# A change to a kernel

A Trainium2 kernel in raw Bass. Each change is traced through the code before it is run; then its result is given, and at the end why.

## The kernel

This version passes the check below.

~~~python
from contextlib import ExitStack
import numpy as np
import concourse.bass as bass
from concourse import mybir
F32 = mybir.dt.float32
BF16 = mybir.dt.bfloat16
I32 = mybir.dt.int32
U32 = mybir.dt.uint32
ALU = mybir.AluOpType
ACT = mybir.ActivationFunctionType
P = 128
NF = 16
E = 256
HALVES = E // P
NL = 3
GROUPS = 4
GR = P // GROUPS
NSETS = NF // 2 + 1
SET = NF * P
DVE_SETS = 6
PROD_RING = 3
NGRP = (NSETS + 1) // 2
BANK = 512
TQ = 4
TF = NF * HALVES // TQ
PIECES = 2
PO = NF // PIECES
NTT = 2 * PIECES
NACC = 2 * NF
JUNK = 4
def build(nc, tables, ids, w0t, w12t, bias0, bias12, dense, w1, b1, w2, b2, w3,
          identity, sel_out, y_out):
    NB = ids.shape[1] // NF
    TURNS = NB // 2
    H1, H2 = w1.shape[1], w2.shape[1]
    M1, M2 = H1 // P, H2 // P
    MB = M1 + M2
    ND = dense.shape[2]
    KH = NL * NF + ND
    NQ = NB * P // BANK
    QB = BANK // P
    with ExitStack() as ctx:
        def sb(name, shape, dt=F32):
            return ctx.enter_context(nc.sbuf_tensor(name, shape, dt))
        def ps(name, shape):
            return ctx.enter_context(nc.psum_tensor(name, shape, F32))
        def sem(name):
            return ctx.enter_context(nc.semaphore(name))
        x_rows = sb("x_rows", [P, 2, NF, E])
        xt = sb("xt", [P, 2, HALVES, NF, P])
        sq = sb("sq", [P, HALVES, NF, P])
        prod = sb("prod", [P, PROD_RING, HALVES, NF, P])
        prod7 = sb("prod7", [P, HALVES, NF, P])
        prod8 = sb("prod8", [P, HALVES, NF // 2, P])
        relu0 = sb("relu0", [P, 2, 2 * BANK])
        y_sb = sb("y_sb", [P, 2, 2, NF, NF])
        outer = sb("outer", [P, PIECES, PO, NF, NF])
        junk = sb("junk", [P, JUNK, NF * NF], BF16)
        z_cur = sb("z_cur", [P, 2, NL, NF])
        z_all = sb("z_all", [P, NB, KH])
        ids_sb = sb("ids_sb", [P, NB * NF], I32)
        ids_cur = sb("ids_cur", [P, 2, NF], U32)
        w0_sb = sb("w0_sb", [P, HALVES, GR])
        w12_sb = sb("w12_sb", [P, HALVES, 2 * NF])
        bias0_sb = sb("bias0_sb", [P, 1])
        bias12_sb = sb("bias12_sb", [P, 2, NF])
        ident = sb("ident", [P, P])
        sel = sb("sel", [P, 2, NF])
        w1_sb = sb("w1_sb", [KH, H1])
        b1_sb = sb("b1_sb", [P, M1])
        w2_sb = sb("w2_sb", [P, M1, H2])
        b2_sb = sb("b2_sb", [P, M2])
        w3_sb = sb("w3_sb", [P, M2])
        y_row = sb("y_row", [1, NB * P])
        feat = prod[0:KH, 0, 0, :, :].rearrange("p f s -> p (f s)")
        h1 = x_rows[:, :, 0:M1 * BANK // E, :].rearrange("p h f e -> p h (f e)").rearrange(
            "p h (m c) -> p h m c", m=M1)
        h2 = prod7[:, :, :, :].rearrange("p h f s -> p h (f s)")[:, :, 0:M2 * BANK].rearrange(
            "p h (m c) -> p h m c", m=M2)
        z_ps = ps("z_ps", [P, 2, 2 * BANK])
        t_ps = ps("t_ps", [P, TF, P])
        z0_ps = ps("z0_ps", [P, BANK])
        y_ps = ps("y_ps", [P, NF, 2 * NF])
        setup_loaded = sem("setup_loaded")
        zeroed = sem("zeroed")
        ids_loaded = sem("ids_loaded")
        mlp_loaded = sem("mlp_loaded")
        ids_copied = sem("ids_copied")
        gathered = [sem("gathered_even"), sem("gathered_odd")]
        batches_free = sem("batches_free")
        xpose_ready = sem("xpose_ready")
        xpose_moved = sem("xpose_moved")
        dve_prod = sem("dve_prod")
        pool_prod = sem("pool_prod")
        set_done = sem("set_done")
        relu_done = sem("relu_done")
        pairs_summed = sem("pairs_summed")
        z0_moved = sem("z0_moved")
        y_ready = sem("y_ready")
        y_moved = sem("y_moved")
        outer_done = sem("outer_done")
        acc_done = sem("acc_done")
        z_stored = sem("z_stored")
        feat_ps_ready = sem("feat_ps_ready")
        feat_ready = sem("feat_ready")
        h_ready = sem("h_ready")
        h_act_done = sem("h_act_done")
        h_dve_done = sem("h_dve_done")
        out_ready = sem("out_ready")
        out_copied = sem("out_copied")
        stored = sem("stored")
        SETUP_LOADS = 5 + GROUPS
        MLP_LOADS = 6
        GATHER = 16 * NF
        block = ctx.enter_context(nc.Block())
        def done_sets(b, k):
            return NSETS * b + k + 1
        @block.sync
        def _(sp):
            sp.dma_start(ids_sb[:, :], ids).then_inc(ids_loaded, 16)
            sp.dma_start(ident[:, :], identity).then_inc(setup_loaded, 16)
            sp.dma_start(w12_sb[:, :, :], w12t.rearrange("(h p) o -> p h o", p=P)).then_inc(setup_loaded, 16)
            sp.dma_start(sel[:, :, :], sel_out).then_inc(setup_loaded, 16)
            sp.dma_start(bias12_sb[:, :, :].rearrange("p l o -> p (l o)"),
                         bias12.to_broadcast([P, 2 * NF])).then_inc(setup_loaded, 16)
            sp.wait_ge(zeroed, 2)
            sp.dma_start(w0_sb[:, :, 0:NF], w0t.rearrange("(h p) o -> p h o", p=P)).then_inc(setup_loaded, 16)
            for j in range(GROUPS):
                sp.dma_start(bias0_sb[j * GR:j * GR + NF, :], bias0).then_inc(setup_loaded, 16)
            sp.dma_start(z_all[:, :, NL * NF:KH], dense).then_inc(mlp_loaded, 16)
            sp.dma_start(w1_sb[:, :], w1).then_inc(mlp_loaded, 16)
            sp.dma_start(b1_sb[:, :], b1).then_inc(mlp_loaded, 16)
            sp.dma_start(w2_sb[:, :, :], w2.rearrange("(m p) n -> p m n", p=P)).then_inc(mlp_loaded, 16)
            sp.dma_start(b2_sb[:, :], b2).then_inc(mlp_loaded, 16)
            sp.dma_start(w3_sb[:, :], w3).then_inc(mlp_loaded, 16)
            sp.wait_ge(out_copied, NQ)
            sp.dma_start(y_out, y_row[:, :]).then_inc(stored, 16)
            sp.wait_ge(stored, 16)
        @block.gpsimd
        def _(pool):
            def gather(b, turn, par, first):
                if not first:
                    pool.wait_ge(gathered[par], GATHER * turn)
                pool.tensor_copy(ids_cur[:, par, :], ids_sb[:, bass.ds(NF * b, NF)]).then_inc(ids_copied, 1)
                if not first:
                    pool.wait_ge(xpose_ready, TQ * (b - 1))
                pool.wait_ge(ids_copied, b + 1)
                pool.sem_inc(batches_free, 1)
                for f in range(NF):
                    pool.indirect_dma_start(
                        out=x_rows[:, par, f, :], out_offset=None, in_=tables[f],
                        in_offset=bass.IndirectOffsetOnAxis(ap=ids_cur[:, par, f:f + 1], axis=0),
                    ).then_inc(gathered[par], 16)
            def products(b, par, first):
                pool.wait_ge(xpose_moved, 2 * TQ * (b + 1))
                if not first:
                    pool.wait_ge(set_done, done_sets(b - 1, 7))
                d = 7
                pool.tensor_tensor(prod7[:, :, 0:NF - d, :], xt[:, par, :, 0:NF - d, :],
                                   xt[:, par, :, d:NF, :], ALU.mult).then_inc(pool_prod, 1)
                pool.tensor_tensor(prod7[:, :, NF - d:NF, :], xt[:, par, :, NF - d:NF, :],
                                   xt[:, par, :, 0:d, :], ALU.mult).then_inc(pool_prod, 1)
                if not first:
                    pool.wait_ge(set_done, done_sets(b - 1, 8))
                d = NF // 2
                pool.tensor_tensor(prod8[:, :, :, :], xt[:, par, :, 0:d, :],
                                   xt[:, par, :, d:NF, :], ALU.mult).then_inc(pool_prod, 1)
            pool.wait_ge(ids_loaded, 16)
            gather(0, 0, 0, True)
            gather(1, 0, 1, True)
            products(0, 0, True)
            gather(2, 1, 0, False)
            products(1, 1, False)
            gather(3, 1, 1, False)
            with pool.Fori(1, TURNS - 1) as turn:
                for par in range(2):
                    products(2 * turn + par, par, False)
                    gather(2 * turn + par + 2, turn + 1, par, False)
            for par in range(2):
                products(NB - 2 + par, par, False)
        @block.scalar
        def _(act):
            act.wait_ge(setup_loaded, 16 * SETUP_LOADS)
            def move_xt(b, par, q, first):
                half, f0 = q // 2, (q % 2) * TF
                act.wait_ge(xpose_ready, TQ * b + q + 1)
                if not first and q == 0:
                    act.wait_ge(dve_prod, 2 * DVE_SETS * (b - 1))
                    act.wait_ge(pool_prod, 3 * (b - 1))
                    act.wait_ge(y_ready, b - 1)
                act.activation(xt[:, par, half, f0:f0 + TF, :], t_ps[:, :, :], ACT.Copy).then_inc(xpose_moved, 1)
                if not (isinstance(b, int) and b == 0) and q == 0:
                    act.wait_ge(set_done, done_sets(b - 1, 0))
                act.activation(sq[:, half, f0:f0 + TF, :], t_ps[:, :, :], ACT.Square).then_inc(xpose_moved, 1)
            def relu_group(b, par, g, early):
                act.wait_ge(set_done, done_sets(b, min(2 * g + 1, NSETS - 1)))
                if not early:
                    act.wait_ge(pairs_summed, NGRP * b + g - 1)
                ring = (NGRP * par + g) % 2
                n = 2 * BANK if 2 * g + 1 < NSETS else BANK // 2
                act.activation(relu0[:, ring, 0:n], z_ps[:, ring, 0:n], ACT.Relu,
                               bias=bias0_sb[:, :]).then_inc(relu_done, 1)
            def move_y(b, par, first):
                act.wait_ge(y_ready, b + 1)
                if not first:
                    act.wait_ge(outer_done, NTT * (b - 1))
                act.activation(y_sb[:, par, :, :, :].rearrange("p l o f -> p (l o) f"),
                               y_ps[:, :, :].rearrange("p f c -> p c f"), ACT.Copy).then_inc(y_moved, 1)
            def sum_piece(b, par, layer, piece, early):
                act.wait_ge(outer_done, NTT * b + PIECES * (layer - 1) + piece + 1)
                for i in range(PO):
                    o = PO * piece + i
                    if not (early and layer == 1 and o < JUNK):
                        act.wait_ge(acc_done, NACC * b + NF * (layer - 1) + o - JUNK + 1)
                    act.activation(junk[:, o % JUNK, :], outer[:, piece, i, :, :].rearrange("p f g -> p (f g)"),
                                   ACT.Relu, bias=bias12_sb[:, layer - 1, o:o + 1],
                                   accum_out=z_cur[:, par, layer, o:o + 1]).then_inc(acc_done, 1)
            def batch(b, par, first, early, last):
                late = not first
                if late:
                    relu_group(b - 1, 1 - par, NGRP - 1, False)
                move_y(b, par, early)
                if not last:
                    move_xt(b + 1, 1 - par, 0, first)
                relu_group(b, par, 0, first)
                if late:
                    sum_piece(b - 1, 1 - par, 1, 0, early)
                if not last:
                    move_xt(b + 1, 1 - par, 1, first)
                if late:
                    sum_piece(b - 1, 1 - par, 1, 1, early)
                relu_group(b, par, 1, first)
                if not last:
                    move_xt(b + 1, 1 - par, 2, first)
                if late:
                    sum_piece(b - 1, 1 - par, 2, 0, early)
                relu_group(b, par, 2, False)
                if late:
                    sum_piece(b - 1, 1 - par, 2, 1, early)
                if not last:
                    move_xt(b + 1, 1 - par, 3, first)
                relu_group(b, par, 3, False)
            for q in range(TQ):
                move_xt(0, 0, q, True)
            batch(0, 0, True, True, False)
            batch(1, 1, False, True, False)
            with act.Fori(1, TURNS - 1) as turn:
                for par in range(2):
                    batch(2 * turn + par, par, False, False, False)
            batch(NB - 2, 0, False, False, False)
            batch(NB - 1, 1, False, False, True)
            relu_group(NB - 1, 1, NGRP - 1, False)
            for layer in (1, 2):
                for piece in range(PIECES):
                    sum_piece(NB - 1, 1, layer, piece, False)
            act.wait_ge(mlp_loaded, 16 * MLP_LOADS)
            for q in range(NQ):
                for m in range(MB):
                    n = q * MB + m
                    if n % 2 == 0:
                        act.wait_ge(h_ready, n + 1)
                        bank = z_ps[:, (n % 4) // 2, (n % 2) * BANK:(n % 2 + 1) * BANK]
                        if m < M1:
                            act.activation(h1[:, q % 2, m, :], bank, ACT.Relu,
                                           bias=b1_sb[:, m:m + 1]).then_inc(h_act_done, 1)
                        else:
                            act.activation(h2[:, q % 2, m - M1, :], bank, ACT.Relu,
                                           bias=b2_sb[:, m - M1:m - M1 + 1]).then_inc(h_act_done, 1)
        @block.vector
        def _(dve):
            dve.memset(w0_sb[:, :, :], 0.0).then_inc(zeroed, 1)
            dve.memset(bias0_sb[:, :], 0.0).then_inc(zeroed, 1)
            def products(b, par, d, first):
                ring = (d - 1) % PROD_RING
                if d == 1:
                    dve.wait_ge(xpose_moved, 2 * TQ * (b + 1))
                if d > PROD_RING:
                    dve.wait_ge(set_done, done_sets(b, d - PROD_RING))
                elif not first:
                    dve.wait_ge(set_done, done_sets(b - 1, d + DVE_SETS - PROD_RING))
                dve.tensor_tensor(prod[:, ring, :, 0:NF - d, :], xt[:, par, :, 0:NF - d, :],
                                  xt[:, par, :, d:NF, :], ALU.mult).then_inc(dve_prod, 1)
                dve.tensor_tensor(prod[:, ring, :, NF - d:NF, :], xt[:, par, :, NF - d:NF, :],
                                  xt[:, par, :, 0:d, :], ALU.mult).then_inc(dve_prod, 1)
            def outer_piece(b, par, layer, piece, early):
                if layer == 1 and piece == 0:
                    dve.wait_ge(pairs_summed, NGRP * (b + 1))
                    dve.tensor_copy(z_cur[:, par, 0, :], z0_ps[:, 0:NF]).then_inc(z0_moved, 1)
                    dve.wait_ge(z0_moved, b + 1)
                    dve.wait_ge(y_moved, b + 1)
                elif layer == 2 and piece == 0:
                    dve.wait_ge(acc_done, NACC * b + NF)
                if not (early and layer == 1):
                    dve.wait_ge(acc_done, NACC * b + NF * (layer - 1) + PO * (piece - 1))
                z = z_cur[:, par, layer - 1, :]
                y = y_sb[:, par, layer - 1, piece * PO:(piece + 1) * PO, :].rearrange("p o f -> p (o f)")
                dve.tensor_tensor(outer[:, piece, :, :, :].rearrange("p o f g -> p (o f) g"),
                                  y.unsqueeze(2).to_broadcast([P, PO * NF, NF]),
                                  z.unsqueeze(1).to_broadcast([P, PO * NF, NF]), ALU.mult).then_inc(outer_done, 1)
            def keep(b, par):
                dve.wait_ge(acc_done, NACC * (b + 1))
                dve.tensor_copy(z_all[:, bass.ds(b, 1), 0:NL * NF],
                                z_cur[:, par, :, :].rearrange("p l o -> p (l o)").unsqueeze(1)
                                ).then_inc(z_stored, 1)
            def batch(b, par, first, early):
                late = not first
                products(b, par, 1, first)
                if late:
                    outer_piece(b - 1, 1 - par, 1, 0, early)
                products(b, par, 2, first)
                if late:
                    outer_piece(b - 1, 1 - par, 1, 1, early)
                products(b, par, 3, first)
                products(b, par, 4, first)
                if late:
                    outer_piece(b - 1, 1 - par, 2, 0, early)
                products(b, par, 5, first)
                if late:
                    outer_piece(b - 1, 1 - par, 2, 1, early)
                products(b, par, 6, first)
                if late:
                    keep(b - 1, 1 - par)
            batch(0, 0, True, True)
            batch(1, 1, False, True)
            with dve.Fori(1, TURNS) as turn:
                for par in range(2):
                    batch(2 * turn + par, par, False, False)
            for layer in (1, 2):
                for piece in range(PIECES):
                    outer_piece(NB - 1, 1, layer, piece, False)
            keep(NB - 1, 1)
            for q in range(NQ):
                dve.wait_ge(feat_ps_ready, q + 1)
                dve.tensor_copy(feat[:, q * BANK:(q + 1) * BANK],
                                t_ps[0:KH, (q % 2) * QB:(q % 2 + 1) * QB, :].rearrange("p b s -> p (b s)")
                                ).then_inc(feat_ready, 1)
            dve.wait_ge(mlp_loaded, 16 * MLP_LOADS)
            for q in range(NQ):
                for m in range(MB):
                    n = q * MB + m
                    if n % 2:
                        dve.wait_ge(h_ready, n + 1)
                        bank = z_ps[:, (n % 4) // 2, (n % 2) * BANK:(n % 2 + 1) * BANK]
                        dst, bia = ((h1[:, q % 2, m, :], b1_sb[:, m:m + 1]) if m < M1 else
                                    (h2[:, q % 2, m - M1, :], b2_sb[:, m - M1:m - M1 + 1]))
                        dve.tensor_scalar(dst, bank, bia, 0.0, ALU.add, ALU.max).then_inc(h_dve_done, 1)
                dve.wait_ge(out_ready, q + 1)
                dve.tensor_copy(y_row[0:1, q * BANK:(q + 1) * BANK],
                                z0_ps[0:1, :] if q % 2 else y_ps[0:1, :, :].rearrange("p f c -> p (f c)")
                                ).then_inc(out_copied, 1)
        @block.tensor
        def _(pe):
            pe.wait_ge(setup_loaded, 16 * SETUP_LOADS)
            def transposes(b, turn, par, q, first):
                half, f0 = q // 2, (q % 2) * TF
                if q == 0:
                    pe.wait_ge(gathered[par], GATHER * (turn + 1))
                if not (first and q == 0):
                    pe.wait_ge(xpose_moved, 2 * (TQ * b + q))
                for i in range(TF):
                    mm = pe.transpose(t_ps[:, i, :], x_rows[:, par, f0 + i, half * P:(half + 1) * P], ident[:, :])
                mm.then_inc(xpose_ready, 1)
            def form_y(b, par, first):
                pe.wait_ge(xpose_moved, 2 * TQ * (b + 1))
                if not first:
                    pe.wait_ge(y_moved, b)
                for f in range(NF):
                    for half in range(HALVES):
                        mm = pe.matmul(y_ps[:, f, :], xt[:, par, half, f, :], w12_sb[:, half, :],
                                       start=(half == 0), stop=(half == HALVES - 1))
                mm.then_inc(y_ready, 1)
            def contract(b, par, k, first):
                ring = (NGRP * par + k // 2) % 2
                if k % 2 == 0 and not (first and k < 4):
                    pe.wait_ge(relu_done, NGRP * b + k // 2 - 1)
                if 1 <= k <= DVE_SETS:
                    pe.wait_ge(dve_prod, 2 * DVE_SETS * b + 2 * k)
                elif k == 7:
                    pe.wait_ge(pool_prod, 3 * b + 2)
                elif k == 8:
                    pe.wait_ge(pool_prod, 3 * b + 3)
                src = (sq[:, :, :, :] if k == 0 else prod7[:, :, :, :] if k == 7 else
                       prod8[:, :, :, :] if k == 8 else prod[:, (k - 1) % PROD_RING, :, :, :])
                pairs = (NF // 2 if k == 8 else NF) // GROUPS
                col = (k % 2) * BANK
                for half in range(HALVES):
                    for j in range(GROUPS):
                        mm = pe.matmul(z_ps[j * GR:(j + 1) * GR, ring, col:col + pairs * P], w0_sb[:, half, :],
                                       src[:, half, j * pairs:(j + 1) * pairs, :],
                                       start=(half == 0), stop=(half == HALVES - 1))
                mm.then_inc(set_done, 1)
            def sum_pairs(b, par, g, first):
                ring = (NGRP * par + g) % 2
                pe.wait_ge(relu_done, NGRP * b + g + 1)
                if g == 0 and not first:
                    pe.wait_ge(z0_moved, b)
                n = 2 * BANK // P if 2 * g + 1 < NSETS else BANK // 2 // P
                for i in range(n):
                    once = g == 0 and i < BANK // P
                    mm = pe.matmul(z0_ps[:, 0:NF], relu0[:, ring, i * P:(i + 1) * P],
                                   sel[:, 0 if once else 1, :], start=(g == 0 and i == 0),
                                   stop=(g == NGRP - 1 and i == n - 1))
                mm.then_inc(pairs_summed, 1)
            def batch(b, turn, par, first, last):
                form_y(b, par, first)
                if not first:
                    sum_pairs(b - 1, 1 - par, NGRP - 1, False)
                for k in range(NSETS):
                    if k and k % 2 == 0:
                        sum_pairs(b, par, k // 2 - 1, first)
                    contract(b, par, k, first)
                    if k % 2 == 0 and k // 2 < TQ and not last:
                        transposes(b + 1, turn + par, 1 - par, k // 2, False)
            for q in range(TQ):
                transposes(0, 0, 0, q, True)
            batch(0, 0, 0, True, False)
            batch(1, 0, 1, False, False)
            with pe.Fori(1, TURNS - 1) as turn:
                for par in range(2):
                    batch(2 * turn + par, turn, par, False, False)
            batch(NB - 2, TURNS - 1, 0, False, False)
            batch(NB - 1, TURNS - 1, 1, False, True)
            sum_pairs(NB - 1, 1, NGRP - 1, False)
            pe.wait_ge(mlp_loaded, 16 * MLP_LOADS)
            pe.wait_ge(z_stored, NB)
            for q in range(NQ):
                if q >= 2:
                    pe.wait_ge(feat_ready, q - 1)
                for i in range(QB):
                    mm = pe.transpose(t_ps[0:KH, (q % 2) * QB + i, :], z_all[:, q * QB + i, :], ident[:, :])
                mm.then_inc(feat_ps_ready, 1)
            def both_done(n):
                pe.wait_ge(h_act_done, (n + 1) // 2)
                if n // 2:
                    pe.wait_ge(h_dve_done, n // 2)
            for q in range(NQ):
                pe.wait_ge(feat_ready, q + 1)
                for m in range(MB):
                    n = q * MB + m
                    if m == M1:
                        both_done(q * MB + M1)
                    elif n >= 4:
                        both_done(n - 3)
                    bank = z_ps[:, (n % 4) // 2, (n % 2) * BANK:(n % 2 + 1) * BANK]
                    if m < M1:
                        mm = pe.matmul(bank, w1_sb[:, m * P:(m + 1) * P], feat[:, q * BANK:(q + 1) * BANK],
                                       start=True, stop=True)
                    else:
                        for k in range(M1):
                            mm = pe.matmul(bank, w2_sb[:, k, (m - M1) * P:(m - M1 + 1) * P],
                                           h1[:, q % 2, k, :], start=(k == 0), stop=(k == M1 - 1))
                    mm.then_inc(h_ready, 1)
                both_done((q + 1) * MB)
                if q >= 2:
                    pe.wait_ge(out_copied, q - 1)
                for k in range(M2):
                    mm = pe.matmul(z0_ps[0:1, :] if q % 2 else y_ps[0:1, :, :].rearrange("p f c -> p (f c)"),
                                   w3_sb[:, k:k + 1], h2[:, q % 2, k, :], start=(k == 0), stop=(k == M2 - 1))
                mm.then_inc(out_ready, 1)
def kernel(**inputs):
    import concourse.bacc as bacc
    from concourse.bass_utils import run_bass_kernel_spmd as run
    a = {k: np.asarray(v) for k, v in inputs.items()}
    n = a["ids"].shape[0]
    nb = n // P
    ws = a["L0_rec_Ws"]
    bs = a["L0_rec_bs"]
    sel = np.zeros((GROUPS, GR, 2, NF), np.float32)
    for o in range(NF):
        sel[:, o, 0, o] = 1.0
        sel[:, o, 1, o] = 2.0
    arrays = {f"tbl_{f}": a[f"tbl_{f}"] for f in range(NF)}
    arrays |= {
        "ids": a["ids"].reshape(nb, P, NF).transpose(1, 0, 2).reshape(P, nb * NF),
        "w0t": ws[0].T,
        "w12t": ws[1:].reshape(2 * NF, E).T,
        "bias0": bs[0].reshape(NF, 1),
        "bias12": bs[1:].reshape(1, 2 * NF),
        "dense": a["dense_ctx"].reshape(nb, P, -1).transpose(1, 0, 2),
        "w1": a["W_top1"],
        "b1": a["b_top1"].reshape(-1, P).T,
        "w2": a["W_top2"],
        "b2": a["b_top2"].reshape(-1, P).T,
        "w3": a["W_top3"].reshape(-1, P).T,
        "identity": np.eye(P, dtype=np.float32),
        "sel_out": sel.reshape(P, 2, NF),
    }
    arrays = {k: np.ascontiguousarray(v) for k, v in arrays.items()}
    nc = bacc.Bacc("TRN2", target_bir_lowering=False, num_devices=1)
    args = [nc.dram_tensor(f"in_{k}", v.shape, mybir.dt.from_np(v.dtype), kind="ExternalInput").ap()
            for k, v in arrays.items()]
    out = nc.dram_tensor("out_y", (1, n), F32, kind="ExternalOutput").ap()
    build(nc, args[:NF], *args[NF:], out)
    r = run(nc, [{f"in_{k}": v for k, v in arrays.items()}], core_ids=[0])
    return r.results[0]["out_y"].reshape(n, 1)
~~~

## The check

Each version is built for the chip and then run in the instruction-level simulator with its race detector on. The run must end, and the outputs must be finite and agree with the reference within bounds. A version can fail by a data race, a semaphore race, a deadlock, NaN or inf, wrong values, a read of memory that it has not written, or a refusal by the build. The simulator fills memory that was never written with NaN and refuses most reads of bytes that still belong to an earlier tile. The race detector takes semaphore waits and drains, with what follows from them, as order. Queue order serves between TensorE's matmuls and transposes, except in the row-tile case below; on another engine it does not order a compute instruction's write after an earlier compute instruction's read, whatever the distance. It also counts as data races, when nothing orders them, two engines on one PSUM bank and 32-partition quadrant, reads included; two matmuls from different row tiles of one tiling mode into one bank and quadrant; and two Pool instructions in which different Q7 cores both read or both write the same 16 partitions, the cores being counted from each operand's start partition. A wait on an engine's compute instruction covers its earlier compute instructions. Most reads of SBUF or PSUM bytes last written under another tensor's name are refused, padding included.

## Change 1, to the kernel above

~~~diff
--- before.py
+++ after.py
@@ -53,6 +53,8 @@
         prod7 = sb("prod7", [P, HALVES, NF, P])
         prod8 = sb("prod8", [P, HALVES, NF // 2, P])
         relu0 = sb("relu0", [P, 2, 2 * BANK])
+        zs_sb = sb("zs_sb", [P, BANK])
+        yt_sb = sb("yt_sb", [P, BANK])
         y_sb = sb("y_sb", [P, 2, 2, NF, NF])
         outer = sb("outer", [P, PIECES, PO, NF, NF])
         junk = sb("junk", [P, JUNK, NF * NF], BF16)
@@ -65,7 +67,7 @@
         bias0_sb = sb("bias0_sb", [P, 1])
         bias12_sb = sb("bias12_sb", [P, 2, NF])
         ident = sb("ident", [P, P])
-        sel = sb("sel", [P, 2, NF])
+        sel = sb("sel", [P, 2, GR])
         w1_sb = sb("w1_sb", [KH, H1])
         b1_sb = sb("b1_sb", [P, M1])
         w2_sb = sb("w2_sb", [P, M1, H2])
@@ -79,8 +81,8 @@
             "p h (m c) -> p h m c", m=M2)
         z_ps = ps("z_ps", [P, 2, 2 * BANK])
         t_ps = ps("t_ps", [P, TF, P])
-        z0_ps = ps("z0_ps", [P, BANK])
-        y_ps = ps("y_ps", [P, NF, 2 * NF])
+        zs_ps = ps("zs_ps", [P, BANK])
+        turn_ps = ps("turn_ps", [P, BANK])
         setup_loaded = sem("setup_loaded")
         zeroed = sem("zeroed")
         ids_loaded = sem("ids_loaded")
@@ -95,7 +97,11 @@
         set_done = sem("set_done")
         relu_done = sem("relu_done")
         pairs_summed = sem("pairs_summed")
+        zs_moved = sem("zs_moved")
+        z0_ready = sem("z0_ready")
         z0_moved = sem("z0_moved")
+        yt_ready = sem("yt_ready")
+        yt_moved = sem("yt_moved")
         y_ready = sem("y_ready")
         y_moved = sem("y_moved")
         outer_done = sem("outer_done")
@@ -200,12 +206,19 @@
                 n = 2 * BANK if 2 * g + 1 < NSETS else BANK // 2
                 act.activation(relu0[:, ring, 0:n], z_ps[:, ring, 0:n], ACT.Relu,
                                bias=bias0_sb[:, :]).then_inc(relu_done, 1)
+            def move_zs(b):
+                act.wait_ge(pairs_summed, NGRP * (b + 1))
+                act.activation(zs_sb[:, :], zs_ps[:, :], ACT.Copy).then_inc(zs_moved, 1)
+            def move_yt(b):
+                act.wait_ge(yt_ready, b + 1)
+                act.activation(yt_sb[:, :], turn_ps[:, :], ACT.Copy).then_inc(yt_moved, 1)
             def move_y(b, par, first):
                 act.wait_ge(y_ready, b + 1)
                 if not first:
                     act.wait_ge(outer_done, NTT * (b - 1))
-                act.activation(y_sb[:, par, :, :, :].rearrange("p l o f -> p (l o) f"),
-                               y_ps[:, :, :].rearrange("p f c -> p c f"), ACT.Copy).then_inc(y_moved, 1)
+                act.activation(y_sb[:, par, :, :, :].rearrange("p l o (j i) -> p (l o) j i", j=GROUPS),
+                               turn_ps[:, :].rearrange("p (i j c) -> p c j i", i=NF // GROUPS, j=GROUPS),
+                               ACT.Copy).then_inc(y_moved, 1)
             def sum_piece(b, par, layer, piece, early):
                 act.wait_ge(outer_done, NTT * b + PIECES * (layer - 1) + piece + 1)
                 for i in range(PO):
@@ -218,8 +231,7 @@
             def batch(b, par, first, early, last):
                 late = not first
                 if late:
-                    relu_group(b - 1, 1 - par, NGRP - 1, False)
-                move_y(b, par, early)
+                    move_zs(b - 1)
                 if not last:
                     move_xt(b + 1, 1 - par, 0, first)
                 relu_group(b, par, 0, first)
@@ -227,19 +239,22 @@
                     sum_piece(b - 1, 1 - par, 1, 0, early)
                 if not last:
                     move_xt(b + 1, 1 - par, 1, first)
+                relu_group(b, par, 1, first)
                 if late:
                     sum_piece(b - 1, 1 - par, 1, 1, early)
-                relu_group(b, par, 1, first)
+                move_yt(b)
                 if not last:
                     move_xt(b + 1, 1 - par, 2, first)
+                move_y(b, par, early)
+                relu_group(b, par, 2, False)
                 if late:
                     sum_piece(b - 1, 1 - par, 2, 0, early)
-                relu_group(b, par, 2, False)
-                if late:
-                    sum_piece(b - 1, 1 - par, 2, 1, early)
                 if not last:
                     move_xt(b + 1, 1 - par, 3, first)
                 relu_group(b, par, 3, False)
+                relu_group(b, par, 4, False)
+                if late:
+                    sum_piece(b - 1, 1 - par, 2, 1, early)
             for q in range(TQ):
                 move_xt(0, 0, q, True)
             batch(0, 0, True, True, False)
@@ -249,7 +264,7 @@
                     batch(2 * turn + par, par, False, False, False)
             batch(NB - 2, 0, False, False, False)
             batch(NB - 1, 1, False, False, True)
-            relu_group(NB - 1, 1, NGRP - 1, False)
+            move_zs(NB - 1)
             for layer in (1, 2):
                 for piece in range(PIECES):
                     sum_piece(NB - 1, 1, layer, piece, False)
@@ -284,8 +299,8 @@
                                   xt[:, par, :, 0:d, :], ALU.mult).then_inc(dve_prod, 1)
             def outer_piece(b, par, layer, piece, early):
                 if layer == 1 and piece == 0:
-                    dve.wait_ge(pairs_summed, NGRP * (b + 1))
-                    dve.tensor_copy(z_cur[:, par, 0, :], z0_ps[:, 0:NF]).then_inc(z0_moved, 1)
+                    dve.wait_ge(z0_ready, b + 1)
+                    dve.tensor_copy(z_cur[:, par, 0, :], turn_ps[:, 0:NF]).then_inc(z0_moved, 1)
                     dve.wait_ge(z0_moved, b + 1)
                     dve.wait_ge(y_moved, b + 1)
                 elif layer == 2 and piece == 0:
@@ -305,26 +320,27 @@
             def batch(b, par, first, early):
                 late = not first
                 products(b, par, 1, first)
+                if late and not early:
+                    keep(b - 2, par)
+                products(b, par, 2, first)
                 if late:
                     outer_piece(b - 1, 1 - par, 1, 0, early)
-                products(b, par, 2, first)
+                products(b, par, 3, first)
                 if late:
                     outer_piece(b - 1, 1 - par, 1, 1, early)
-                products(b, par, 3, first)
                 products(b, par, 4, first)
+                products(b, par, 5, first)
                 if late:
                     outer_piece(b - 1, 1 - par, 2, 0, early)
-                products(b, par, 5, first)
+                products(b, par, 6, first)
                 if late:
                     outer_piece(b - 1, 1 - par, 2, 1, early)
-                products(b, par, 6, first)
-                if late:
-                    keep(b - 1, 1 - par)
             batch(0, 0, True, True)
             batch(1, 1, False, True)
             with dve.Fori(1, TURNS) as turn:
                 for par in range(2):
                     batch(2 * turn + par, par, False, False)
+            keep(NB - 2, 0)
             for layer in (1, 2):
                 for piece in range(PIECES):
                     outer_piece(NB - 1, 1, layer, piece, False)
@@ -346,7 +362,7 @@
                         dve.tensor_scalar(dst, bank, bia, 0.0, ALU.add, ALU.max).then_inc(h_dve_done, 1)
                 dve.wait_ge(out_ready, q + 1)
                 dve.tensor_copy(y_row[0:1, q * BANK:(q + 1) * BANK],
-                                z0_ps[0:1, :] if q % 2 else y_ps[0:1, :, :].rearrange("p f c -> p (f c)")
+                                (zs_ps if q % 2 else turn_ps)[0:1, :]
                                 ).then_inc(out_copied, 1)
         @block.tensor
         def _(pe):
@@ -360,15 +376,27 @@
                 for i in range(TF):
                     mm = pe.transpose(t_ps[:, i, :], x_rows[:, par, f0 + i, half * P:(half + 1) * P], ident[:, :])
                 mm.then_inc(xpose_ready, 1)
-            def form_y(b, par, first):
-                pe.wait_ge(xpose_moved, 2 * TQ * (b + 1))
+            def form_yt(b, par, first):
                 if not first:
-                    pe.wait_ge(y_moved, b)
-                for f in range(NF):
-                    for half in range(HALVES):
-                        mm = pe.matmul(y_ps[:, f, :], xt[:, par, half, f, :], w12_sb[:, half, :],
+                    pe.wait_ge(z0_moved, b)
+                for half in range(HALVES):
+                    for j in range(GROUPS):
+                        mm = pe.matmul(turn_ps[j * GR:(j + 1) * GR, :], w12_sb[:, half, :],
+                                       xt[:, par, half, j * GROUPS:(j + 1) * GROUPS, :],
                                        start=(half == 0), stop=(half == HALVES - 1))
+                mm.then_inc(yt_ready, 1)
+            def form_y(b):
+                pe.wait_ge(yt_moved, b + 1)
+                for i in range(NF // GROUPS):
+                    mm = pe.transpose(turn_ps[:, i * P:(i + 1) * P], yt_sb[:, i * P:(i + 1) * P], ident[:, :])
                 mm.then_inc(y_ready, 1)
+            def form_z0(b):
+                pe.wait_ge(zs_moved, b + 1)
+                pe.wait_ge(y_moved, b + 1)
+                for i in range(BANK // P):
+                    mm = pe.matmul(turn_ps[:, 0:NF], zs_sb[:, i * P:(i + 1) * P], sel[:, 0, 0:NF],
+                                   start=(i == 0), stop=(i == BANK // P - 1))
+                mm.then_inc(z0_ready, 1)
             def contract(b, par, k, first):
                 ring = (NGRP * par + k // 2) % 2
                 if k % 2 == 0 and not (first and k < 4):
@@ -393,24 +421,31 @@
                 ring = (NGRP * par + g) % 2
                 pe.wait_ge(relu_done, NGRP * b + g + 1)
                 if g == 0 and not first:
-                    pe.wait_ge(z0_moved, b)
-                n = 2 * BANK // P if 2 * g + 1 < NSETS else BANK // 2 // P
-                for i in range(n):
-                    once = g == 0 and i < BANK // P
-                    mm = pe.matmul(z0_ps[:, 0:NF], relu0[:, ring, i * P:(i + 1) * P],
-                                   sel[:, 0 if once else 1, :], start=(g == 0 and i == 0),
-                                   stop=(g == NGRP - 1 and i == n - 1))
+                    pe.wait_ge(zs_moved, b)
+                for k in range(2 * g, min(2 * g + 2, NSETS)):
+                    n = BANK if k < NSETS - 1 else BANK // 2
+                    j = k % GROUPS
+                    mm = pe.matmul(zs_ps[j * GR:(j + 1) * GR, 0:n],
+                                   sel[:, 0 if k == 0 else 1, :],
+                                   relu0[:, ring, (k % 2) * BANK:(k % 2) * BANK + n],
+                                   start=(k < GROUPS), stop=(k + GROUPS >= NSETS), skip_group_check=True)
                 mm.then_inc(pairs_summed, 1)
             def batch(b, turn, par, first, last):
-                form_y(b, par, first)
-                if not first:
-                    sum_pairs(b - 1, 1 - par, NGRP - 1, False)
                 for k in range(NSETS):
-                    if k and k % 2 == 0:
+                    if k in (2, 4, 6):
                         sum_pairs(b, par, k // 2 - 1, first)
                     contract(b, par, k, first)
+                    if k == 0 and not first:
+                        sum_pairs(b - 1, 1 - par, NGRP - 1, False)
                     if k % 2 == 0 and k // 2 < TQ and not last:
                         transposes(b + 1, turn + par, 1 - par, k // 2, False)
+                    if k == 1 and not first:
+                        form_z0(b - 1)
+                    if k == 3:
+                        form_yt(b, par, first)
+                    if k == 4:
+                        form_y(b)
+                sum_pairs(b, par, NGRP - 2, first)
             for q in range(TQ):
                 transposes(0, 0, 0, q, True)
             batch(0, 0, 0, True, False)
@@ -421,6 +456,7 @@
             batch(NB - 2, TURNS - 1, 0, False, False)
             batch(NB - 1, TURNS - 1, 1, False, True)
             sum_pairs(NB - 1, 1, NGRP - 1, False)
+            form_z0(NB - 1)
             pe.wait_ge(mlp_loaded, 16 * MLP_LOADS)
             pe.wait_ge(z_stored, NB)
             for q in range(NQ):
@@ -454,7 +490,7 @@
                 if q >= 2:
                     pe.wait_ge(out_copied, q - 1)
                 for k in range(M2):
-                    mm = pe.matmul(z0_ps[0:1, :] if q % 2 else y_ps[0:1, :, :].rearrange("p f c -> p (f c)"),
+                    mm = pe.matmul((zs_ps if q % 2 else turn_ps)[0:1, :],
                                    w3_sb[:, k:k + 1], h2[:, q % 2, k, :], start=(k == 0), stop=(k == M2 - 1))
                 mm.then_inc(out_ready, 1)
 def kernel(**inputs):
@@ -465,7 +501,7 @@
     nb = n // P
     ws = a["L0_rec_Ws"]
     bs = a["L0_rec_bs"]
-    sel = np.zeros((GROUPS, GR, 2, NF), np.float32)
+    sel = np.zeros((GROUPS, GR, 2, GR), np.float32)
     for o in range(NF):
         sel[:, o, 0, o] = 1.0
         sel[:, o, 1, o] = 2.0
@@ -483,7 +519,7 @@
         "b2": a["b_top2"].reshape(-1, P).T,
         "w3": a["W_top3"].reshape(-1, P).T,
         "identity": np.eye(P, dtype=np.float32),
-        "sel_out": sel.reshape(P, 2, NF),
+        "sel_out": sel.reshape(P, 2, GR),
     }
     arrays = {k: np.ascontiguousarray(v) for k, v in arrays.items()}
     nc = bacc.Bacc("TRN2", target_bir_lowering=False, num_devices=1)
~~~

### Trace

1. The diff in order.
- SBUF: new `zs_sb`, `yt_sb` [128,512], 2 KiB each per partition; `sel` grows from 2×16 to 2×32.
- PSUM: `z0_ps`, `y_ps` become `zs_ps`, `turn_ps`, one bank each.
- Semaphores: `zs_moved`, `z0_ready`, `yt_ready`, `yt_moved`.
- ScalarE: `move_zs`, `move_yt`; `move_y` reads `turn_ps` through a 4-D view; `batch` reordered; group 4 of batch b now runs in batch b.
- VectorE: z0 comes from `turn_ps[:, 0:NF]` behind `z0_ready`; `keep` comes one batch later; `outer_piece` shifts.
- TensorE: `form_yt`, `form_y` (transposes), `form_z0`, column-tiled `sum_pairs`, new `batch` order.
- MLP tail: outputs go to `zs_ps`/`turn_ps`. Host: `sel` shape.

2. Space. SBUF bytes per partition: x_rows 32768, xt 32768, sq 16384, prod 49152, prod7 16384, prod8 8192, relu0 8192, zs_sb+yt_sb 4096, y_sb 4096, outer 2·8·256·4=16384, junk 2048, z_cur 384. Sum: 190848. Then w0 256, w12 256, ident 512, sel 256, small biases about 140, ids_cur 128: about 192400. The rest (`z_all`, `w1_sb`, `w2_sb`, `w3_sb`, `b1_sb`, `b2_sb`, `y_row`, `ids_sb`) depends on sizes not printed. Growth is 4096+128 bytes, so the total cannot be formed. PSUM: z_ps 4 banks, t_ps 8·128·4=4096 bytes, 2 banks, plus one and one: 8, as before (`y_ps` was 16·32·4=2048).

3. Does `form_yt` give the layout `move_y` expects? Group j moves xt fields 4j..4j+3, 512 columns, into partitions 32j..32j+31: row 32j+c, column i·128+s holds Y[c, field 4j+i, s]. The transpose of block i puts Y at [s, i·128+32j+c]. The view `(i j c) -> p c j i` with i=4, j=4 leaves c=32, and output `(l o) (j i)` has f=4j+i. Both sides are [128,32,4,4]. The slice `j*GROUPS:(j+1)*GROUPS` is four fields since NF/GROUPS is also 4. Values agree. The group split `(j i)` is contiguous, so dims may merge on that side; four dims in all is the [partition + 3] form.

4. Is `sum_pairs` right in value? Set k sums into row group j=k%4: k=0,4,8 in group 0; 1,5 in 1; 2,6 in 2; 3,7 in 3. Weight `sel[:,·,:]` [128,32] sums the four partition groups to row o, with rows 16–31 zero. start holds for k<4, each on its own quadrant, whole 512 columns. stop for k>=5: 5,6,7,8. Set 4 is a middle. Set 8 writes 256 columns onto bits already set by 0. `first_mm` clears only the written quadrant, by the Trainium skill's page on PSUM, so the groups are independent. Squares weigh 1, pairs 2; set 8 covers f and f+8 once, 8 pairs: pairs=2 per group, n=256. Then `form_z0` contracts zs_sb rows with `sel[:,0,0:16]`, which again sums the four groups, over four 128-column blocks: out[s,o]. Same total.

5. Are `relu0` rows 16–31 finite? w0 columns 16–31 are memset to zero and bias0 rows too, so relu gives 0. All 128 partitions of zs are written, since each group writes 32 columns of weight. That explains `GR` in `sel`. `turn_ps` likewise: 32 weight columns per group.

6. TensorE order within batch b: contract0, sum_pairs(b-1,4), transposes0, contract1, form_z0(b-1), sum_pairs 0, contract2, transposes1, contract3, form_yt, sum_pairs 1, contract4, transposes2, form_y, contract5, sum_pairs 2, contract6, transposes3, contract7, contract8, sum_pairs 3. Group 4's sum falls in batch b+1.

7. ScalarE order in batch b: move_zs(b-1), move_xt 0, relu 0, sum_piece(b-1,1,0), move_xt 1, relu 1, sum_piece(1,1), move_yt, move_xt 2, move_y, relu 2, sum_piece(2,0), move_xt 3, relu 3, relu 4, sum_piece(2,1).
move_zs(b-1) needs pairs_summed 5b, from sum_pairs(b-1,4), which needs relu_done 5b (relu 4 of b-1, earlier) and contract(b,0). The latter waits relu_done 5b-1 and sq data, moved in batch b-1. Fine.

8. The `sum_piece(b-1,1,0)` wait needs outer_piece(b-1,1,0) on VectorE, after products 1, keep(b-2), products 2. keep(b-2) waits acc_done 32(b-1): sum_piece(b-2,2,1), at ScalarE's batch b-1 end. products 1 waits xpose_moved 8(b+1), done in batch b-1. products(b,1) waits set_done of (b-1,4), ring of d=4; products(b,2) of (b-1,5). Then z0_ready b: form_z0(b-1) needs zs_moved b, y_moved b (batch b-1), and TensorE past contract1, needing products 1. contract1 does not wait relu. ScalarE's relu 0 needs set_done of (b,1). No circle there.

9. move_xt(b+1,1), before relu 1, waits xpose_ready 4(b+1)+2, transposes1 after contract2, which follows sum_pairs 0 (relu 0 done before) and needs products 2 and relu_done 5b+0. Fine. relu 1 needs contract3: products 3 follows outer_piece(1,0), whose outer waits acc_done 32(b-1)+16·0+8·(-1), satisfied. products 3 waits set_done(b-1,6). Fine. sum_piece(1,1) needs outer_piece(1,1) after products 3; its acc wait is 32(b-1)+0. relu 1's wait on pairs_summed 5b+0 is sum_pairs(b-1,4), done. move_yt needs form_yt after contract3: fine. move_xt 2 needs transposes2 after sum_pairs 1 (relu 1 done) and contract4, needing products 4 (set_done(b,1)). Fine.

10. move_y needs y_ready: form_y follows transposes2, whose wait is xpose_moved 2(4(b+1)+2), quarters 0 and 1 of b+1, done; plus yt_moved b+1, done. outer_done 4(b-1): outer pieces of b-2, done by batch b-1. relu 2 needs set_done(b,5): products 5 follows products 4, set_done(b,2). sum_piece(2,0) needs outer_piece(2,0) after products 5, waiting acc_done 32(b-1)+16 (done) and +16-8. relu 3 needs contract7, which needs products 6 (set_done(b,3)) and the pool products of prod7: set_done(b-1,7). But move_xt 3 first: transposes3 follows contract6, requiring products 6, after outer_piece(2,0), fine. outer_piece(2,1) after products 6 waits acc_done 32(b-1)+16+0. relu 4 needs contract8, whose relu_done wait is 5b+3, groups 0–2; pairs_summed 5b+3 is sum_pairs 2, before contract6. relu 3 waits pairs_summed 5b+2. No cycle found.

11. turn_ps hand-offs: form_yt(b) waits z0_moved b (VectorE copy of z0(b-1)); form_z0(b-1) waits y_moved b; form_y waits yt_moved; move_y waits y_ready. Does form_yt's wait on VectorE complete? outer_piece(b-1,1,0) precedes products 3, so contract3 already implies it. form_yt reads xt(b): xpose_moved is no longer waited directly; contract3 waited dve_prod, and the products followed xpose_moved 8(b+1). Transitive order holds. xt overwrite by move_xt(b+2,0) in batch b+1 waits `y_ready` b+1 now from the transposes, later than form_yt on TensorE. Good; dve_prod and pool_prod waits remain.

12. zs_ps: sum_pairs(b,0) waits zs_moved b; move_zs(b-1) reads after pairs_summed 5b. zs_sb rewrite in move_zs(b) versus form_z0(b-1) reads: it waits pairs_summed 5(b+1), a later TensorE instruction. yt_sb rewrite at move_yt(b+1): yt_ready b+2 follows form_y(b). Good. Between form_yt's column tiles and form_y: column tiles share one row tile, and full-array successors start after waits.

13. Does any matmul pair use different row tiles? Every stationary operand starts at partition 0. None. relu0 slot: relu group g waits pairs_summed g-1, the slot's sum two before. z_ps slot reuse waits relu_done 5b+k/2-1, groups up to k/2-2. Good.

14. z_cur, with `keep` late. par of b-2 equals par of b. z_cur[par] is rewritten by outer_piece(b,1,0) in batch b+1 and sum_piece(b) there. keep(b-2) reads in batch b on VectorE; the z0 copy of batch b on z_cur[par,0] is a VectorE write after a VectorE read, which queue order does not cover. Layers 1,2 are written by ScalarE's sum_piece calls for b, from sum_piece(b,1,0) on, in ScalarE batch b+1, behind outer_done, a later VectorE instruction, so covered. For the z0 copy at batch b+1, VectorE waits z0_ready b+1: form_z0(b) follows contracts that waited dve_prod of products(b,2..6), issued after keep(b-2). A wait on an instruction covers earlier ones, so ordered. keep(b) late waits 32(b-1), met.

15. End of VectorE: `keep(NB-2,0)`, then outer pieces, `keep(NB-1,1)`; z_stored counts: batches 2..NB-1 give keep 0..NB-3, then two, NB. Early in batch 1: `early` True so none; batch 2 keeps 0. In Fori `b - 2` is an expression, handled as `b - 1` was. outer_piece(NB-1,2,1) after keep: ScalarE tail runs all sum_pieces. outer_piece(NB-1,1,0) needs form_z0(NB-1), after move_zs(NB-1), after final sum_pairs. Fine.

16. outer WAR: outer[piece] rewritten waits acc_done of the reading sums; y_sb[par] rewrite waits outer_done 4(b-1). For outer_piece(b,1,piece 0) it waits 32b-8: sums of layer 2 piece 0. Same waits as before.

17. MLP tail: q=0 writes turn_ps[0:1]. z0_moved NB is implied by z_stored NB. q=1 writes zs_ps; move_zs(NB-1) precedes. Names: all reads of row 0 follow a matmul with start. feat overlays prod slot 0 and t_ps, unchanged. h1 in z_ps after relu_done, implied by final sums. First-batch: form_yt(0) skips z0_moved; move_yt(0) in ScalarE batch 0 follows relu 1. move_xt(b+1,0,first) in batch 0, q==0, is `not first` false; batch 1 moves xt(2) with y_ready 1. Good.

18. Legality: `skip_group_check` concerns the interleaved-group check; form_yt uses plain start/stop in disjoint quadrants, as contract does. Transposes into turn_ps are fp32 [128,128] at 512-byte offsets. moving N=512. `move_y` output [128,32,4,4] and input strides 1,32,128 are four dims. Operands hold.

19. Forecast: no fault found. The riskiest access is the shared `turn_ps` bank, closed by `pe.wait_ge(z0_moved, b)`, `yt_moved`, and `y_moved` in `form_z0`; the residual risk is SBUF space of unprinted sizes.

Verdict before the run: it passes the check (chance of passing: 80 in 100).

### Result

The version failed with a data race.

~~~text
RaceCondition: Single-core race (core 0)
WRITE(sq) without proper synchronization with prior op READ(sq) which is PE instruction #39, but this WRITE is only synchronized with PE instructions through #32.
Prior Instruction I-1666 :  PE Matmult out=[dt.float32@z_ps_set+131072:[[2048, 32], [1, 512]]] in=[dt.float32@sq_set+3072:[[4096, 128], [1, 512]], dt.float32@w0_sb_set+32:[[64, 128], [1, 32]]] start_tensor_calc=False stop_tensor_calc=True tile_size=(128, 32) tile_position=(0, 64) 
Current Instruction I-492 : ACT Activation out=[dt.float32@sq_set+3072:[[4096, 128], [1, 1024]]] in=[dt.float32@t_ps_set:[[1024, 128], [1, 1024]], 0, 1, 0] func=ActivationFunctionType.Square  update:S[xpose_moved]++1
~~~

## Trying a fix

The READ is PE #39: 32 setup transposes, then the half-1, j=2 matmul of `contract(0, 0, 0, True)` at `sq_set+3072`. The ACT WRITE `I-492` covers half 1, fields 8 to 15, hence `move_xt(0, 0, 3, True)`; it is synchronized only through #32, the last transpose. So TensorE can read `sq` before ScalarE fills it. The old `form_y` opened each batch with `pe.wait_ge(xpose_moved, 2 * TQ * (b + 1))`; the change deleted that line, and `contract` waits on no data for k=0. For b>0, `sum_pairs` of group 3 waits for a relu issued after the last move; batch 0 lacks this. A repair must order all eight moves before k=0's matmuls. `contract` is where the other sources' waits stand. `form_yt` needs none of its own: `dve_prod` precedes it.

~~~diff
--- before.py
+++ after.py
@@ -402,5 +402,7 @@
                 if k % 2 == 0 and not (first and k < 4):
                     pe.wait_ge(relu_done, NGRP * b + k // 2 - 1)
-                if 1 <= k <= DVE_SETS:
+                if k == 0:
+                    pe.wait_ge(xpose_moved, 2 * TQ * (b + 1))
+                elif 1 <= k <= DVE_SETS:
                     pe.wait_ge(dve_prod, 2 * DVE_SETS * b + 2 * k)
                 elif k == 7:
~~~

The count 8(b+1) includes both moves of all four quarters, so `sq` is complete before set 0. For batch 0 the moves need only setup transposes; for later batches they precede group 3's relu, which TensorE already awaits, so no circle is added. Next-batch increments need a transpose after this wait, so the count is safe. The recounted `turn_ps`, `zs_ps` and `z_cur` hand-offs hold; the remaining risk is a fault hidden behind this early stop. Chance of passing: 89 in 100.

The patched version passed the check.

The pass confirms that the k = 0 wait orders the read of `sq`, and no further fault showed; the patched version was not run on a chip. It cures the fault and gives up only batch 0's unsafe early start. The same wait at the head of `batch` would serve.

## Why change 1 failed

Engines run in parallel and synchronize only through semaphores, by the Trainium skill's architecture page, so a read of another engine's output needs a wait that covers the write. In the passing kernel the wait at the head of `form_y`, ahead of every contract, gave it. A chip would be harmed by the loss, since the matmuls may read `sq` before it is written.

The trace in hindsight. Step 7 went wrong: it closed `contract(b,0)` with "The latter waits relu_done 5b-1 and sq data, moved in batch b-1. Fine." Being moved earlier was taken for a wait. Batch 0's contract, where `not (first and k < 4)` drops the `relu_done` wait, was never run by hand.

Step 11 noticed the removed wait, "xpose_moved is no longer waited directly", but tested only `form_yt`'s read of `xt`. Listing every TensorE read that followed the old `form_y` would have added the read of `sq` at k = 0, which `dve_prod` does not guard. Step 17's "First-batch" remarks look at `form_yt`, `move_yt` and `move_xt`, not at this contract.

Slips elsewhere: step 17 says "h1 in z_ps", but `h1` is a view of `x_rows`; only its matmul results pass through `z_ps`. It also has `feat` overlay `t_ps`, but `feat` is a view of `prod` alone, filled from `t_ps`. Step 14 ends with "keep(b) late waits 32(b-1)", which is the wait of `keep(b - 2, par)`; `keep(b)` waits for 32(b+1).

To carry over. When a change removes or moves a block that opened with a semaphore wait, list every later read on that engine which relied on the wait, not only the block's own reads. Trace the first trip separately, where `first` flags switch off waits that cover later trips.
